# A change to a kernel

A Trainium2 kernel in raw Bass. Each change is traced through the code before it is run; then its result is given, and at the end why.

## The inputs

From the reference program:

~~~python
kernel_name = 'mk_gps_d2_gnn_r16_a771d1'
~~~

The reference program's inputs, by name, type and shape:

~~~text
x: float32 [625, 1024]
src: int32 [20000]
dst: int32 [20000]
edge_type_8: int32 [20000]
L0_gnn_weight: float32 [8, 1024, 1024]
L0_gnn_root: float32 [1024, 1024]
L0_gnn_bias: float32 [1024]
L0_gnn_w_gate: float32 [2048, 1024]
L0_gnn_b_gate: float32 [1024]
L0_mix_Wq: float32 [1024, 1024]
L0_mix_bq: float32 [1024]
L0_mix_Wk: float32 [1024, 1024]
L0_mix_bk: float32 [1024]
L0_mix_Wv: float32 [1024, 1024]
L0_mix_bv: float32 [1024]
L0_mix_Wo: float32 [1024, 1024]
L0_mix_bo: float32 [1024]
L0_ffn_q_nw: float32 [255, 1024]
L0_ffn_q_nb: float32 [255]
L0_ffn_q_w1: float32 [256, 1024, 16]
L0_ffn_q_b1: float32 [256, 16]
L0_ffn_q_w2: float32 [256, 16, 1024]
L0_ffn_q_b2: float32 [256, 1024]
L0_ffn_k_nw: float32 [255, 1024]
L0_ffn_k_nb: float32 [255]
L0_ffn_k_w1: float32 [256, 1024, 16]
L0_ffn_k_b1: float32 [256, 16]
L0_ffn_k_w2: float32 [256, 16, 1024]
L0_ffn_k_b2: float32 [256, 1024]
L0_ffn_v_nw: float32 [255, 1024]
L0_ffn_v_nb: float32 [255]
L0_ffn_v_w1: float32 [256, 1024, 16]
L0_ffn_v_b1: float32 [256, 16]
L0_ffn_v_w2: float32 [256, 16, 1024]
L0_ffn_v_b2: float32 [256, 1024]
L0_ffn_f_nw: float32 [255, 1024]
L0_ffn_f_nb: float32 [255]
L0_ffn_f_w1: float32 [256, 1024, 16]
L0_ffn_f_b1: float32 [256, 16]
L0_ffn_f_w2: float32 [256, 16, 1024]
L0_ffn_f_b2: float32 [256, 1024]
L1_gnn_W: float32 [1024, 1024]
L1_gnn_b: float32 [1024]
L1_mix_Wq: float32 [1024, 1024]
L1_mix_bq: float32 [1024]
L1_mix_Wk: float32 [1024, 1024]
L1_mix_bk: float32 [1024]
L1_mix_Wv: float32 [1024, 1024]
L1_mix_bv: float32 [1024]
L1_mix_Wo: float32 [1024, 1024]
L1_mix_bo: float32 [1024]
L1_ffn_index_b: int32 [128]
L1_ffn_index_t: int32 [128]
L1_ffn_sw1: float32 [512, 1024]
L1_ffn_sb1: float32 [512]
L1_ffn_sw2: float32 [512, 1024]
L1_ffn_sb2: float32 [512]
L1_ffn_sw3: float32 [1024, 512]
L1_ffn_sb3: float32 [1024]
L1_ffn_s_ln_g: float32 [512]
L1_ffn_s_ln_b: float32 [512]
L1_ffn_sg_w: float32 [1, 1024]
L1_ffn_sg_b: float32 [1]
L1_ffn_eg_w: float32 [8, 1024]
L1_ffn_eg_b: float32 [8]
L1_ffn_exp_bias: float32 [8]
L1_ffn_ew1: float32 [8, 512, 1024]
L1_ffn_eb1: float32 [8, 512]
L1_ffn_ew2: float32 [8, 512, 1024]
L1_ffn_eb2: float32 [8, 512]
L1_ffn_ew3: float32 [8, 1024, 512]
L1_ffn_eb3: float32 [8, 1024]
L1_ffn_sel_ln_g: float32 [512]
L1_ffn_sel_ln_b: float32 [512]
~~~

## The kernel

This version passes the check below. Parts that the changes do not touch are left out, as marked.

~~~python
from contextlib import ExitStack
import concourse.bass as bass
from concourse import mybir
F32 = mybir.dt.float32
F32R = mybir.dt.float32r
F16 = mybir.dt.float16
I32 = mybir.dt.int32
U32 = mybir.dt.uint32
ALU = mybir.AluOpType
ACT = mybir.ActivationFunctionType
AX = mybir.AxisListType
N = 625
NT = 5
TP = 628
TH = 314
D = 1024
KD = 8
NE = 20000
EJ = 160
# ... lines 20 to 22 left out
ROWS = [128, 128, 128, 128, 113]
# ... lines 24 to 31 left out
class Lane:
    def __init__(self, sem, soft=False):
        self.sem, self.n, self.steps, self.passed, self.soft = sem, 0, [], {}, soft
    def wait(self, *tickets):
        for sem, v in flat(tickets):
            k = id(sem)
            if self.passed.get(k, 0) < v:
                self.passed[k] = v
                self.steps.append(lambda e, s=sem, v=v: e.wait_ge(s, v))
    def do(self, fn, *tickets):
        self.wait(*tickets)
        self.n += 1
        self.steps.append(lambda e: fn(e).then_inc(self.sem, 1))
        return (self.sem, self.n)
# ... lines 46 to 49 left out
        before, sem, ticket = slot.next(self)
# ... lines 51 to 54 left out
        before, sem, ticket = slot.next(self)
# ... lines 56 to 75 left out
class Chain:
    def __init__(self, sem, dsem, flag, ready, lanes, entry):
        self.sem, self.dsem, self.flag, self.ready, self.lanes, self.entry = sem, dsem, flag, ready, lanes, entry
# ... lines 79 to 85 left out
    def queue(self):
        for lane in self.lanes:
            lane.wait(self.ready)
            lane.steps.append(lambda e, lane=lane: self.run(e, lane))
    def run(self, e, lane):
        v = self.value[id(lane)] = e.value_load(self.flag, min_val=0, max_val=1)
        with e.If(v > 0):
            for sem, n in flat(self.entry):
                e.wait_ge(sem, n)
            base = dmas = 0
# ... lines 96 to 104 left out
            e.wait_ge(self.sem, base)
        e.end_ifs()
    def steps(self, e, lane, steps, base, dmas, i):
        d = 0
        for k, (l, fn, is_dma) in enumerate(steps):
            d += is_dma
            if l is lane:
                e.wait_ge(self.sem, base + k)
# ... lines 113 to 125 left out
class Carve:
    def __init__(self, mem, start, end):
        self.mem, self.at, self.end = mem, start, end
    def both(self, words):
        at = slice(self.at, self.at + words)
        self.at += words
        assert self.at <= self.end
        return self.mem.f[:, at], self.mem.r[:, at]
    def __call__(self, words, dt=F32):
        f, r = self.both(words)
        return r if dt is F32R else f if dt is F32 else f.bitcast(dt)
# ... lines 137 to 145 left out
        before = (c.sem, c.n) if c.n else None
# ... lines 147 to 153 left out
        self.sem, self.size, self.have, self.at = sem, size, {False: [], True: []}, {False: 0, True: 0}
# ... lines 155 to 162 left out
def tt(L, out, a, b, op, *w):
    return L.do(lambda e: e.tensor_tensor(out, a, b, op), *w)
def ts(L, out, a, s1, op0, *w, s2=None, op1=None):
    if op1 is None:
        return L.do(lambda e: e.tensor_scalar(out, a, s1, None, op0=op0), *w)
    return L.do(lambda e: e.tensor_scalar(out, a, s1, s2, op0=op0, op1=op1), *w)
def stt(L, out, a, s, b, op0, op1, *w):
    return L.do(lambda e: e.scalar_tensor_tensor(out, a, s, b, op0=op0, op1=op1), *w)
def cpy(L, out, a, *w):
    return L.do(lambda e: e.tensor_copy(out, a), *w)
def acopy(L, out, a, *w):
    return L.do(lambda e: e.copy(out, a), *w)
def act(L, out, a, f, *w, bias=0.0, scale=1.0, accum=None):
    return L.do(lambda e: e.activation(out, a, f, bias=bias, scale=scale, accum_out=accum), *w)
def red(L, out, a, op, *w):
    return L.do(lambda e: e.tensor_reduce(out, a, axis=AX.X, op=op), *w)
def recip(L, out, a, *w):
    return L.do(lambda e: e.reciprocal(out, a), *w)
def mset(L, out, v, *w):
    return L.do(lambda e: e.memset(out, v), *w)
def mm(L, out, lhsT, rhs, start, stop, report=False):
    fn = lambda e: e.matmul(out, lhsT, rhs, start=start, stop=stop)
    if report:
        return L.do(fn)
    L.quiet(fn)
def tr(L, out, in_, ident, report=False):
# ... lines 189 to 192 left out
class Kernel:
    def __init__(self, nc, ctx, I, out, upto):
        self.nc, self.ctx, self.I, self.out, self.upto = nc, ctx, I, out, upto
        sem = lambda n: ctx.enter_context(nc.semaphore(n))
        self.V, self.A, self.T, self.P, self.S = [Lane(sem("count_" + n), n == "gpsimd") for n in
                                                  ("vector", "scalar", "tensor", "gpsimd", "sync")]
        self.sem = sem
# ... lines 200 to 206 left out
        self.Y = sb("Y", 10240)
        self.G = sb("G", 14336)
        self.C = sb("C", 2200)
        self.ps = ctx.enter_context(nc.psum_tensor("ps", [128, 8, 512], F32))
        self.cpos = 0
        self.bank = [None] * 8
# ... lines 213 to 216 left out
        self.due, self.turn, self.share = [], 0, 0
# ... lines 218 to 221 left out
    def const(self, words, dt=F32):
        c = Carve(self.C, self.cpos, 2200)
        a = c(words, dt)
        self.cpos = c.at
        return a
# ... lines 227 to 242 left out
    def split(self):
        s, d = self.inload.pop(0)
        hi = self.ring.r[:, s * 4096:s * 4096 + 2048]
        raw = self.ring[:, s * 4096 + 2048:(s + 1) * 4096]
        lo = self.ring.r[:, s * 4096 + 2048:(s + 1) * 4096]
        a = acopy(self.A, hi, raw, d)
        n = 2048 - self.share
        v = [tt(self.V, lo[:, :n], raw[:, :n], hi[:, :n], ALU.subtract, a)]
        if self.share:
            v.append(tt(self.P, lo[:, n:], raw[:, n:], hi[:, n:], ALU.subtract, a))
        self.inring.append((hi, lo, v, s))
    def prep(self, n):
        while self.load():
            pass
        while self.inload and len(self.inring) < n:
            self.split()
    def pop(self, ahead=2):
        self.prep(1 + ahead)
        return self.inring.pop(0)
# ... lines 262 to 268 stand in the diff
        self.iota = self.const(320, F16)
        self.iotap = self.const(1)
# ... lines 271 to 299 stand in the diff
        self.ready = ts(P, self.valid, self.tok1, float(N), ALU.is_le, w, pads)
    def stats(self, x, M, st, mv, *w):
        V = self.V
        V.wait(*w)
        a = V.do(lambda e: e.bn_stats(st[:M, 0:6], x[:M, 0:512]))
        b = V.do(lambda e: e.bn_stats(st[:M, 6:12], x[:M, 512:1024]))
        return V.do(lambda e: e.bn_aggr(mv[:M, 0:2], st[:M, 0:12].rearrange("p (a b) -> p a b", a=2)), b)
    def newton(self, r, v, eps, tmp, *w):
        V = self.V
        a = stt(V, tmp, v, eps, r, ALU.add, ALU.mult, *w)
        a = stt(V, tmp, tmp, -0.5, r, ALU.mult, ALU.mult, a)
# ... lines 311 to 333 stand in the diff
            T.wait(self.bank[b])
            for k in range(4):
                pe = tr(T, self.ps[:, b, k * 128:k * 128 + M], src[:M, (4 * q + k) * 128:(4 * q + k + 1) * 128],
                        self.ident[:M, :M], report=k == 3)
            p = self.ps[:, b, :].rearrange("p (b c) -> p b c", c=128)[:, :, :M]
            c = (slice(None), slice(4 * q, 4 * q + 4), slice(t * 128, t * 128 + M))
            a = acopy(self.A, hi[c], p, pe)
            v = tt(self.V, lo[c], p, hi[c], ALU.subtract, a)
            self.bank[b] = v
            out += [a, v]
        return out
    def defer(self, n, fn):
        self.due.append([n, fn])
    def tick(self):
        for d in self.due:
            d[0] -= 1
        while self.due and self.due[0][0] <= 0:
            self.due.pop(0)[1]()
    def product(self, h, groups, stat, evac, banks, *w, after=None, piece=None, need=None):
        T = self.T
        def unit(g, t, chunk):
            hi, lo, v, s = chunk
# ... lines 356 to 364 left out
            for kk in range(4):
                xh, xl = stat(g * 4 + kk)
                xh, xl = xh[:, t * 128:t * 128 + M], xl[:, t * 128:t * 128 + M]
# ... lines 368 to 396 left out
    def joint(self, units):
        chunks = {}
        for t in range(NT):
            for i, unit in enumerate(units):
                for g in range(2):
                    if t == 0:
                        chunks[i, g] = self.pop(0)
# ... lines 404 to 406 left out
        self.prep(2)
    def bcast(self, dst, src, slot, *w):
        return self.S.dma(slot, dst, src.partition_broadcast(128), *w)
    def xk(self, base):
        hi = base.r[:, 0:KD * TP].rearrange("p (k t) -> p k t", k=KD)
        lo = base.r[:, KD * TP:2 * KD * TP].rearrange("p (k t) -> p k t", k=KD)
        return hi, lo
    def input_tiles(self, XN, S0, st, mvs):
        V, A, P, S, G = self.V, self.A, self.P, self.S, self.G
        xh, xl = self.xk(self.X)
        x = [self.Y[:, 5160 + t * D:5160 + (t + 1) * D] for t in range(4)] + [G[:, 0:D]]
        xn = [G[:, (1 + t) * D:(2 + t) * D] for t in range(NT)]
# ... lines 419 to 437 stand in the diff
        xh, xl = self.xk(self.X)
        Yh = Y.r[:, 0:2560].rearrange("p (t c) -> p t c", t=NT)
        Yl = Y.r[:, 2560:5120].rearrange("p (t c) -> p t c", t=NT)
        u = Y[:, 5120:10240].rearrange("p (t c) -> p t c", t=NT)
        m = Carve(G, 0, 13312)
        cb = [m(NT * TP, F32R).rearrange("p (s c) -> p s c", s=NT) for _ in range(2)]
        Aa = m(NT * TP).rearrange("p (s c) -> p s c", s=NT)
        cs = m(640)
        m = Carve(G, m.at, 13312)
        stg = [m(TP, F32R) for _ in range(4)]
        bc = G[:, 13312:14336]
        sb = self.slot()
        stat = lambda k: (xh[:, k, :], xl[:, k, :])
        bw = self.bcast(bc, I["gb"], sb, mixdone)
        uw = [[None] * 2 for _ in range(NT)]
# ... lines 453 to 459 stand in the diff
        for h in range(2):
            self.gemm(h, 2, stat, evroot, [0, 1, 2, 3, 4])
            next(build)
        z = mset(P, cs[:, TP:640], 0.0, mixdone)
# ... lines 464 to 489 left out
        def count_C(r):
            nonlocal csr
            T.wait(csw[r], self.bank[7])
            for t in range(NT):
                pe = mm(T, self.ps[:, 7, 2 * t:2 * t + 2], cs[:, t * 128:(t + 1) * 128], self.one2, True, True,
                        report=t == NT - 1)
# ... lines 496 to 604 left out
        V, A, P, T = self.V, self.A, self.P, self.T
# ... lines 606 to 637 left out
        V, T = self.V, self.T
# ... lines 639 to 667 left out
    def route(self, dec, dw, R, keep, m, *w):
        V, T = self.V, self.T
# ... lines 670 to 701 left out
        self.bank[7] = [b, topw, manyw]
# ... lines 703 to 726 left out
        self.bank[7] = [iw, b]
        L = Ls.rearrange("p (g l) -> p g l", g=16)
        Lw = tt(V, L, self.iota[:, 1:17].unsqueeze(1).to_broadcast([128, 16, 16]),
                lc.unsqueeze(2).to_broadcast([128, 16, 16]), ALU.is_equal, b)
        R.update(many=many, manyw=manyw, idx=idx.bitcast(U32), iw=iw, L=L, Lw=Lw, leaf=leafi.bitcast(U32), liw=liw,
                 leafi=leafi, top=top, topw=topw)
        yield
    def leaves(self, trees, rows, rowsw, m, mh, mb, gelu, free, piece):
        V, A, P, T, S = self.V, self.A, self.P, self.T, self.S
# ... lines 736 to 747 left out
        xw, tw, hw, pw, bw, many = {}, {}, {}, {}, {}, {}
        last = {}
        rd = last.get
        def biases(k):
            f, lo, hi = b1[k % 2]
# ... lines 753 to 762 left out
        def trans(i):
# ... lines 764 to 766 left out
            T.wait(self.bank[0], self.bank[1], xw[i])
# ... lines 768 to 773 left out
            for b, e in ((0, w[3]), (1, pe)):
                p = self.ps[:, b, :].rearrange("p (k n) -> p k n", k=4)
                ks = slice(4 * b, 4 * b + 4)
# ... lines 777 to 781 left out
        def first(i):
            j, k, g = i % 2, i // 16, i % 16
            R = trees[k][1]
# ... lines 785 to 787 left out
            T.wait(v, tw[i], bw[k], self.bank[2])
            sel = self.id16[:16, g:g + 1].to_broadcast([16, 128])
# ... lines 790 to 812 left out
        def flip(i):
            j = i % 2
            T.wait(self.bank[3], hw[i])
            for s in range(2):
                pe = tr(T, self.ps[:, 3, s * 128:(s + 1) * 128], hx[j][:, s * 128:(s + 1) * 128], self.ident,
                        report=s == 1)
            last["hx", j] = pe
            h, l = ht[j]
            p = self.ps[:, 3, 0:256].rearrange("p (s n) -> p s n", s=2)
            a = acopy(A, h, p, pe, rd(("ht", j)), free)
            self.bank[3] = pw[i] = tt(V, l, p, h, ALU.subtract, a)
# ... lines 824 to 861 left out
    def many_tokens(self, trees, rows, gelu, *w):
        V, A, P, T = self.V, self.A, self.P, self.T
        name = trees[0][0]
        top, flag, ready = trees[0][1]["top"], self.const(1, I32), [R["topw"] for _, R, _, _ in trees]
        for _, R, _, _ in trees[1:]:
            ready = tt(V, top, top, R["top"], ALU.max, ready)
        ready = ts(V, flag, top, 128.0, ALU.is_gt, ready)
# ... lines 869 to 874 left out
        st = m(1024)
# ... lines 876 to 878 left out
        I = self.I
        ps = self.ps
        ch = Chain(self.sem("many_" + name), self.sem("many_dma_" + name), flag[0:1, 0:1], ready, self.lanes, w)
        ch.part()
        for t in range(NT):
            M = ROWS[t]
            ch.dma(A, lambda e, i, t=t, M=M: e.dma_start(st[:M, :], rows[t * 128:t * 128 + M, :]))
            def flip(e, i, M=M):
                for k in range(KD):
                    r = e.transpose(ps[:, k // 4, (k % 4) * 128:(k % 4) * 128 + M], st[:M, k * 128:(k + 1) * 128],
                                    self.ident[:M, :M])
                return r
# ... lines 891 to 893 left out
        for name, R, out, _ in trees:
            self.many_in_tree(ch, name, R, out, gelu, xT, w1, w2, b1, tmp, hx, acc, hT, mask, leaf, cur)
        ch.queue()
    def many_in_tree(self, ch, name, R, out, gelu, xT, w1, w2, b1, tmp, hx, acc, hT, mask, leaf, cur):
        V, A, T, I, ps = self.V, self.A, self.T, self.I, self.ps
# ... lines 899 to 909 left out
        for t in range(NT):
# ... lines 911 to 917 left out
            def flip(e, i, M=M):
                for s in range(2):
                    r = e.transpose(ps[:, 1, s * 128:s * 128 + M], hx[:M, s * 128:(s + 1) * 128], self.ident[:M, :M])
                return r
# ... lines 922 to 946 left out
        V = self.V
# ... lines 948 to 963 left out
    def prep_rows(self, tree, hi, lo, stg, free, done):
        P, S, T = self.P, self.S, self.T
        name, R, src, srcw = tree
        a, b = stg
        ready = None
        for t in range(NT + 1):
# ... lines 970 to 972 left out
            if t < NT:
# ... lines 974 to 977 left out
                ready = tt(P, a[:M, :], a[:M, :], b[:M, :], ALU.add, d, g)
            yield
    def attention(self, v, kw, qw, XF, xfw, YD, yt, free, unit):
        V, A, P, T, S = self.V, self.A, self.P, self.T, self.S
        X, Y, G = self.X, self.Y, self.G
        qh, ql = self.xk(Y)
        kh, kl = self.xk(G)
        name, R, src, srcw = v
# ... lines 986 to 1008 left out
        def scores(t):
# ... lines 1010 to 1013 left out
            for k in range(KD):
# ... lines 1015 to 1019 left out
                for th in range(2):
                    r = slice(th * TH, th * TH + TH)
                    pe = mm(T, self.ps[:M, b0 + th, 0:TH], ql[:, k, c], kh[:, k, r], False, k == KD - 1,
                            report=k == KD - 1 and th == 1)
# ... lines 1024 to 1039 left out
        def flip(t):
            M = ROWS[t]
            c = slice(t * 128, t * 128 + M)
            T.wait(self.bank[6], self.bank[7], pw[t])
            for j in range(NT):
                pe = tr(T, self.ps[:ROWS[j], 6 + j // 4, (j % 4) * 128:(j % 4) * 128 + M],
                        Pm[t % 3][:M, j * 128:j * 128 + ROWS[j]], self.ident[:M, :M], report=j >= 3)
            pfree[t % 3] = pe
            p = self.ps[:, 6, :].rearrange("p (j c) -> p j c", j=4)[:, :, :M]
            p4 = self.ps[:113, 7, 0:M]
            a = acopy(A, qh[:, 0:4, c], p, pe, dead[t])
            b = acopy(A, qh[:113, 4, c], p4)
            d = tt(V, ql[:, 0:4, c], p, qh[:, 0:4, c], ALU.subtract, a)
            e = tt(V, ql[:113, 4, c], p4, qh[:113, 4, c], ALU.subtract, b)
            self.bank[6] = self.bank[7] = [a, b, d, e]
            ptw[t] = [a, b, d, e]
        yw, self.ydw = [None] * NT, []
        yfree = [None] * 3
        def values(t):
# ... lines 1059 to 1076 left out
            st = self.store(A, self.slot(), YD[r0, :], yn[i][:M, :], a)
# ... lines 1078 to 1101 left out
    def gnn1(self, xready, x2, S2, aw, free, after):
        V, A, P, T, S, I = self.V, self.A, self.P, self.T, self.S, self.I
        G, Y = self.G, self.Y
        xh, xl = self.xk(self.X)
        at = [G.r[:, i * 3140:(i + 1) * 3140].rearrange("p (s c) -> p s c", s=NT) for i in range(2)]
        hh = [Y.r[:, i * 2560:(i + 1) * 2560].rearrange("p (t c) -> p t c", t=NT) for i in range(2)]
        bc = G[:, 6280:7304]
        tmp = [G[:, 7304:7816], G[:, 7816:8328]]
        bw = self.bcast(bc, I["g1b"], self.slot(), free)
# ... lines 1111 to 1116 left out
        def evh(h, t, p, pe):
# ... lines 1118 to 1123 left out
            b = act(A, hh[0][:M, t, :], x, ACT.Copy, a, self.dinvw, read, (T.sem, T.n), scale=dv[:M, t:t + 1])
# ... lines 1125 to 1152 left out
        V, A = self.V, self.A
# ... lines 1154 to 1162 left out
    def moe_index(self, m, *w):
        V, P, T, S, I = self.V, self.P, self.T, self.S, self.I
        ii, f = self.const(2, I32), self.const(8)
        eq, lt = m(128), m(128)
        gi, si = self.const(1, I32), self.const(1, I32)
        sl = [self.slot() for _ in range(2)]
        d = [S.dma(sl[0], ii[:, 0:1], I["ib"], *w), S.dma(sl[1], ii[:, 1:2], I["it"], *w)]
        q = lambda i: f[:, i:i + 1]
        a = cpy(V, f[:, 0:2], ii, d, (V.sem, V.n))
        b = ts(V, q(2), q(0), 0.0, ALU.is_lt, a)
        b = tt(V, q(0), q(0), q(2), ALU.add, b)
        b = ts(V, q(2), q(0), 0.0, ALU.is_equal, b)
        c = ts(V, q(3), q(1), 0.0, ALU.is_lt, b)
        c = stt(V, q(1), q(3), float(N), q(1), ALU.mult, ALU.add, c)
        d = ts(V, q(3), q(1), 0.0, ALU.is_ge, c)
        d = tt(V, q(2), q(2), q(3), ALU.mult, d)
        d = ts(V, q(3), q(1), float(N) - 1, ALU.is_le, d)
        d = tt(V, q(2), q(2), q(3), ALU.mult, d)
        e = ts(V, q(4), q(1), 0.0, ALU.max, d, s2=float(N) - 1, op1=ALU.min)
        g = cpy(V, gi, q(4), e)
        g6 = ts(V, q(6), q(2), -100000.0, ALU.mult, g, s2=100000.0, op1=ALU.add)
        g7 = tt(V, q(7), q(6), q(1), ALU.add, g6)
        yield
        T.wait(g7, self.bank[7])
        pe = tr(T, self.ps[:, 7, 0:128], q(7).to_broadcast([128, 128]), self.ident, report=True)
        h = ts(V, eq, self.ps[:, 7, 0:128], q(1), ALU.is_equal, pe)
        self.bank[7] = h
        k = ts(V, lt, self.iota[:, 0:128], self.iotap, ALU.is_lt, h)
        k = tt(V, eq, eq, lt, ALU.mult, k)
        k = red(V, q(5), eq, ALU.max, k)
        k = ts(V, q(5), q(5), 100000.0, ALU.mult, k)
        k = tt(V, q(5), q(5), q(4), ALU.add, k)
        k = tt(V, si, q(5), q(6), ALU.add, k)
        self.moe = gi.bitcast(U32), g, si.bitcast(U32), k
        yield
    def ffn1(self, x3, xw, X3, x3d, XN3, xn3d, out, free):
        V, A, P, T, S, I = self.V, self.A, self.P, self.T, self.S, self.I
        xh, xl = self.xk(self.X)
# ... lines 1201 to 1208 left out
        sc, oh = m(10), m(8)
        ti = m(1, I32)
        f = m(8)
        mv, st = m(8), m(12)
        m2 = Carve(self.G, 5120, 14336)
        hi, lo = [m2(D, F32R).rearrange("p (k n) -> p k n", k=KD) for _ in range(2)]
        bs1, bs2, bg, bb = m2(512), m2(512), m2(512), m2(512)
# ... lines 1216 to 1219 left out
        bw = {}
# ... lines 1221 to 1229 left out
        sel = {}
        def gates():
            a = acopy(A, gw[2], gw[0], gwd)
            b = tt(V, gw[1], gw[0], gw[2], ALU.subtract, a)
            T.wait(b, sel["xm"], self.bank[7])
# ... lines 1235 to 1268 left out
        def ev2(h, t, p, pe):
# ... lines 1270 to 1275 left out
            def flip():
                T.wait(c, self.bank[7])
                for k in range(4):
                    pe = tr(T, self.ps[:, 7, k * 128:k * 128 + M], x[:, k * 128:(k + 1) * 128], self.ident[:M, :M],
                            report=k == 3)
                sfree[i] = pe
                pp = self.ps[:, 7, :].rearrange("p (k n) -> p k n", k=4)[:, :, :M]
                cs = slice(t * 128, t * 128 + M)
                d = acopy(A, sth[:, :, cs], pp, pe, free)
                self.bank[7] = tt(V, stl[:, :, cs], pp, sth[:, :, cs], ALU.subtract, d)
                shw[t] = self.bank[7]
# ... lines 1287 to 1329 left out
        def after(g, t):
            if (g, t) == (1, 2):
                sel["xm"] = self.split_T(osel, 128, 0, hi, lo, gxm)
                sel["xmread"] = (T.sem, T.n)
# ... lines 1334 to 1356 left out
        def flip():
            T.wait(zw, self.bank[7])
            for k in range(4):
                pe = tr(T, self.ps[:, 7, k * 128:(k + 1) * 128], h1[:, k * 128:(k + 1) * 128], self.ident,
                        report=k == 3)
            pp = self.ps[:, 7, :].rearrange("p (k n) -> p k n", k=4)
            d = acopy(A, zt[0], pp, pe)
            sel["z"] = self.bank[7] = tt(V, zt[1], pp, zt[0], ALU.subtract, d)
# ... lines 1365 to 1377 left out
        for e in range(8):
# ... lines 1379 to 1384 left out
            for c in range(2):
                bk = 2 * (e % 3) + c
                wh, wl, v, s = self.pop()
                T.wait(v, sel["z"], self.bank[bk])
                for k in range(4):
# ... lines 1390 to 1392 left out
                    pe = mm(T, self.ps[:, bk, :], zt[1][:, k, :], wh[:, n], False, k == 3, report=k == 3)
# ... lines 1394 to 1397 left out
                else:
                    ow[c] = stt(V, acc, self.ps[:, bk, :], oh[:, e:e + 1], acc, ALU.mult, ALU.add, pe, ow[c],
# ... lines 1400 to 1402 left out
    def load_edges(self, *w):
        S, I = self.S, self.I
        m = Carve(self.G, 6400, 8192)
        e = [m(EJ, I32) for _ in range(3)]
        sl = [self.slot() for _ in range(3)]
# ... lines 1408 to 1414 stand in the diff
    def rank_edges(self):
        V, P, T, S = self.V, self.P, self.T, self.S
        G = self.G
        src, dst, typ = self.edges
        word, addr, b5 = self.word, self.addr, self.b5
        O = G[:, 0:3200].bitcast(F16)
        L = G[:, 3200:6400].bitcast(F16)
        m = Carve(G, 6880, 8192)
        sh, bi = m(EJ, I32), m(EJ, I32)
        bf = m(EJ // 2, F16)
# ... lines 1425 to 1427 left out
        self.SORT = self.dram("SORT", [128 * NCH, 1], I32)
        fill = self.G[:, 3200:3400].bitcast(I32)
        f = mset(P, fill, 1023 * 128, self.ready, self.rfreeY)
# ... lines 1431 to 1433 left out
        b = ts(V, sh, src, 127, ALU.bitwise_and)
        c = tt(V, word, word, sh, ALU.bitwise_or, a, b)
        a = ts(V, bi, src, 7, ALU.logical_shift_right)
        b = stt(V, bi, bi, 8.0, typ, ALU.mult, ALU.add, a)
        c = cpy(V, bf, bi, b)
# ... lines 1439 to 1447 stand in the diff
        for i in range(1, 10):
            a = tt(V, L4[:, :, i, :], L4[:, :, i - 1, :], O4[:, :, i - 1, :], ALU.add, a, o)
            if i % 3 == 0:
                yield
# ... lines 1452 to 1454 left out
        a = cpy(V, T16, T32, a)
        T.wait(a, self.bank[7])
        mm(T, self.ps[:, 7, 0:40], self.tri, T16, True, True)
        pe = mm(T, self.ps[:, 7, 64:104], self.ones16, T16, True, True, report=True)
        m = Carve(self.Y, 5160, 10240)
        P2 = m(640).rearrange("p (J b) -> p J b", b=40)
        R = m(1600)
        rank, ri, r7 = m(EJ), m(EJ, I32), m(EJ, I32)
        a = cpy(V, P2[:, 0, :], self.ps[:, 7, 0:40], pe, self.rfreeY)
        z = red(V, self.most, self.ps[:, 7, 64:104], ALU.max)
        self.bank[7] = [a, z]
# ... lines 1466 to 1493 left out
        self.scattered = [x.ticket() for x in sl]
        self.ranked = [d, o, a]
        yield
    def build_C(self, cb, m, *free):
        V, A, P, T = self.V, self.A, self.P, self.T
# ... lines 1499 to 1502 left out
        do = [m(TP // 2, F16) for _ in range(6)]
# ... lines 1504 to 1513 left out
        def hots(k):
            r, s = k // NT, k % NT
            hot[k] = []
            for c in range(5):
                i = (5 * k + c) % 6
                col = (s * 8 + r) * 5 + c
# ... lines 1520 to 1537 left out
    def many_edges(self, *w):
        V, A, P, T = self.V, self.A, self.P, self.T
        m = Carve(self.G, 0, 8192)
        wi, bt = m(EJ, I32), m(EJ, I32)
        ws, wd, bf, me = m(EJ), m(EJ), m(EJ), m(EJ)
        cur = m(1)
        so, do = m(64, F16), m(TP // 2, F16)
# ... lines 1545 to 1565 left out
        for j in range(EC):
            def hot(e, i, j=j):
                e.tensor_scalar(so, self.iota[:, 0:128], ws[:, j:j + 1], me[:, j:j + 1], op0=ALU.is_equal, op1=ALU.mult)
                return e.tensor_scalar(do, self.iota[:, 0:TP], wd[:, j:j + 1], None, op0=ALU.is_equal)
            def mul(e, i, j=j):
                e.matmul(self.ps[:, 5, 0:TH], so, do[:, 0:TH], start=j == 0, stop=j == EC - 1)
                return e.matmul(self.ps[:, 6, 0:TH], so, do[:, TH:TP], start=j == 0, stop=j == EC - 1)
            ch.step(V, hot)
            ch.step(T, mul)
        ch.step(A, lambda e, i: e.copy(ct.rearrange("p (a b) -> p a b", a=2), self.ps[:, 5:7, 0:TH]))
# ... lines 1576 to 1580 left out
    def pads(self, base, *w):
        v = base.r[:, 0:2 * KD * TP].rearrange("p (a b) -> p a b", b=TP)[:, :, N:TP]
        return cpy(self.P, v, self.zero.unsqueeze(2).to_broadcast([128, 2 * KD, TP - N]), *w)
    def mix(self, name, sin, sinw, sout, layer, xready, yfree, mfree, piece, keepx=None, post=None, feed=None):
        nc, V, A, T, S = self.nc, self.V, self.A, self.T, self.S
        I = self.I
# ... lines 1587 to 1595 stand in the diff
        tmp = [tm[:, 0:512], tm[:, 512:1024]]
        bc, bcr = m.both(1024)
        bqc = m(8)
        tq = m(TP).rearrange("p (a b) -> p a b", a=2)
        Kt = Y[:, 0:2560].rearrange("p (t c) -> p t c", t=5)
        Vt = Y[:, 2560:2560 + 2600].rearrange("p (t j c) -> p t j c", t=5, j=4)
# ... lines 1602 to 1608 stand in the diff
        kread = None
        bfree = mfree
        nt = 0
        for h in range(2):
            kw, vw = [None] * 5, [None] * 5
            bk = self.bcast(bc[:, 0:512], I[name + "bk"][0:1, h * 512:(h + 1) * 512], sl, bfree)
            def evk(h, t, p, pe):
# ... lines 1616 to 1618 left out
                x = tt(V, a, p, bc[:M, 0:512], ALU.add, pe, bk, tfree)
                y = ts(V, b, a, 0.0, ALU.min, x)
                z = act(A, b, b, ACT.Exp, y)
                kw[t] = stt(V, Kt[:M, t, :], a, 0.0, b, ALU.max, ALU.add, z, kread, yfree)
                tfree[0] = tfree[1] = kw[t]
                return x
            stat = lambda k: (xh[:, k, :], xl[:, k, :])
# ... lines 1626 to 1629 left out
            def evv(h, t, p, pe):
# ... lines 1631 to 1634 left out
                vw[t] = tt(V, Vt[:M, t, :, 0:128], p.rearrange("p (j c) -> p j c", j=4),
                           bc[:M, 512:1024].rearrange("p (j c) -> p j c", j=4), ALU.add, pe, bv, z2, kread)
# ... lines 1637 to 1643 left out
            for jj in range(4):
                j = h * 4 + jj
                bb = 5 + jj % 3
                T.wait(kw, vw, self.bank[bb])
                for t in range(NT):
                    M = ROWS[t]
                    pe = mm(T, self.ps[:, bb, 0:130], Kt[:M, t, jj * 128:(jj + 1) * 128], Vt[:M, t, jj, :],
                            t == 0, t == NT - 1, report=t == NT - 1)
                last = None
# ... lines 1653 to 1669 stand in the diff
        nw = [None, None]
        rfree = [tfree[0], bfree]
        ofw = [[None, None] for _ in range(8)]
        ow = [[None, None] for _ in range(8)]
        def attend(j, th):
# ... lines 1675 to 1709 stand in the diff
                b0 = 2 * i
                for k in range(KD):
                    if k == 4 and j:
                        attend(j - 1, 0)
                    if k == 6 and j:
                        attend(j - 1, 1)
                        piece()
                    if k in (1, 5) and 6 <= j < 8:
                        scale((j - 6) * 2 + k // 5, 0)
                    if k in (3, 7) and 6 <= j < 8:
                        scale((j - 6) * 2 + k // 7, 1)
                    T.wait(v, xready, self.bank[b0], self.bank[b0 + 1])
                    wh = hi[:, k * 256 + jj * 128:k * 256 + jj * 128 + 128]
                    wl = lo[:, k * 256 + jj * 128:k * 256 + jj * 128 + 128]
                    for th in range(2):
                        sl_ = slice(th * TH, (th + 1) * TH)
                        o = self.ps[:, b0 + th, 0:TH]
                        mm(T, o, wh, xh[:, k, sl_], k == 0, False)
                        mm(T, o, wh, xl[:, k, sl_], False, False)
                    for th in range(2):
                        sl_ = slice(th * TH, (th + 1) * TH)
                        pe = mm(T, self.ps[:, b0 + th, 0:TH], wl, xh[:, k, sl_], False, k == KD - 1,
                                report=k == KD - 1 and th == 1)
                p = self.ps[:, b0:b0 + 2, 0:TH]
                a = ts(V, tq, p, bqc[:, j:j + 1], ALU.add, pe, tq0, tqfree, s2=0.0, op1=ALU.min)
                r = act(A, qt[i], p, ACT.Relu, a, qfree[i], bias=bqc[:, j:j + 1])
                e = act(A, tq, tq, ACT.Exp, a)
# ... lines 1737 to 1742 stand in the diff
        def tail(g, t):
# ... lines 1744 to 1752 stand in the diff
        sbuf = [q.rearrange("p a b -> p (a b)")[:, 0:512] for q in (qt[0], tq)]
        sfree = [qfree[0], tqfree]
        ofree = [None, None]
        bo = self.bcast(bc2, I[name + "bo"], sl)
        n = 0
# ... lines 1758 to 1780 left out
def program(nc, ins, out, upto=99):
    ctx = ExitStack()
    with ctx:
        K = Kernel(nc, ctx, ins, out, upto)
        I = ins
# ... lines 1786 to 1814 left out
        V, A, T, P, S = K.V, K.A, K.T, K.P, K.S
        K.consts()
        XN = K.dram("XN", [N, D])
        S0 = K.dram("S0", [N, D])
# ... lines 1819 to 1838 stand in the diff
                next(rk[0])
        xw = K.xw
        sw = K.mix("m0", S0, K.s0w, S1, 0, xw, [K.ready], [K.ready], lambda: next(rk[0], None), feed=feed)
        for _ in rk[0]:
            pass
        mixdone = [sw, (T.sem, T.n), (V.sem, V.n), (A.sem, A.n)]
# ... lines 1845 to 1851 stand in the diff
            a = K.ffn_norm(x1, xf, M, sts[:, 12 * (t % 2):12 * (t % 2) + 12], mv8[:, 8 * t:8 * t + 8], w)
            xfd.append(K.store(A, K.slot(), XF[t * 128:t * 128 + M, :], xf[:M, :], a))
            def flip():
                xfw[t] = K.split_T(xf, M, t, xh, xl, a, K.xdead)
            K.defer(4, flip)
        K.gnn0(xw, S1, sw, XN, mixdone, post)
        now = lambda: [(L.sem, L.n) for L in (V, A, T, P)]
        gated = now()
        K.share = 512
        mt, mk = Carve(K.G, 0, 10048), Carve(K.G, 10048, 14336)
        R = {n: {} for n in "qkvf"}
        dec = {n: K.decide("f" + n, xh, xl, xfw, mt, gated) for n in "qkv"}
# ... lines 1864 to 1875 left out
        prep = {}
# ... lines 1877 to 1938 left out
        nw = [None] * NT
# ... lines 1940 to 1943 left out
        def flip(t):
            x2t[t] = K.split_T(xn2[t], ROWS[t], t, xh, xl, nw[t], free) + [zx]
# ... lines 1946 to 1955 left out
        mfree = free
# ... lines 1957 to 1960 left out
        xfr = [mfree, mfree]
        def post(t, w):
# ... lines 1963 to 1966 left out
            xn = K.G[:, 5120 + i * D:6144 + i * D]
            a = K.norm(x3[t], xn, M, sts[:, 12 * i:12 * i + 12], mv8[:, 8 * t:8 * t + 8], w, xfr[i])
            x3d.append(K.store(P, K.slot(), X3[t * 128:t * 128 + M, :], x3[t][:M, :], w))
            st = K.store(P, xs[i], XN3[t * 128:t * 128 + M, :], xn[:M, :], a)
            xn3d.append(st)
            def flip():
# ... lines 1973 to 1979 stand in the diff
        S.wait(K.stores)
        with nc.Block() as block:
            block.sync(S.run)
            block.vector(V.run)
# ... lines 1984 to 1986 left out
def layout(i):
# ... lines 1988 to 1994 left out
    def edges(e, pad):
        return np.concatenate([e, np.full(128 * EJ - NE, pad, e.dtype)]).reshape(EJ, 128).T
# ... lines 1997 to 2050 left out
~~~

## The check

Each version is built for the chip and then run in the instruction-level simulator with its race detector on. The run must end, and the outputs must be finite and agree with the reference within bounds. A version can fail by a data race, a semaphore race, a deadlock, NaN or inf, wrong values, a read of memory that it has not written, or a refusal by the build. The simulator fills memory that was never written with NaN and refuses most reads of bytes that still belong to an earlier tile.

## Change 1, to the kernel above

~~~diff
--- before.py
+++ after.py
@@ -262,7 +262,7 @@
     def consts(self):
         V, P = self.V, self.P
         m = Carve(self.G, 6880, 8192)
-        it, row, col, s0 = m(128, I32), m(640, I32), m(1, I32), m(512, I32)[:8, :]
+        it, row, col, s0 = m(128, I32), m(640, I32), m(1, I32), self.Y[:16, 0:1024].bitcast(I32)
         self.ident = self.const(128)
         self.tri = self.const(64, F16)
         self.ones16 = self.const(64, F16)
@@ -271,29 +271,27 @@
         self.eps = self.const(1)
         self.eps0 = self.const(1)
         self.zero = self.const(1)
-        self.ones = self.const(2)
         self.one2 = self.const(2)
-        self.sel = self.const(512, F32R)
+        self.sel = self.const(1024, F32R)
         self.id16 = self.const(16, F32R)
         self.valid = self.const(5)
         self.tok1 = self.const(5)
+        mset(P, self.eps, 1e-5)
         p = P.do(lambda e: e.iota(it, [[1, 128]], base=0, channel_multiplier=-1))
+        self.identw = ts(P, self.ident, it, 0.0, ALU.is_equal, p)
         q = P.do(lambda e: e.iota(row, [[1, 640]], base=0, channel_multiplier=0))
         r = P.do(lambda e: e.iota(col, [[1, 1]], base=0, channel_multiplier=1))
-        ts(P, self.ident, it, 0.0, ALU.is_equal, p)
-        ts(P, self.tri, it, 0.0, ALU.is_gt)
+        ts(P, self.tri, it, 0.0, ALU.is_gt, p)
         cpy(P, self.iota, row, q)
         cpy(P, self.iotap, col, r)
         mset(P, self.ones16, 1.0)
-        mset(P, self.eps, 1e-5)
         mset(P, self.eps0, 1e-30)
-        mset(P, self.ones, 1.0)
         mset(P, self.one2, 1.0)
         self.inv = self.const(40).rearrange("p (r t) -> p r t", r=8)
         self.deg = self.const(20).rearrange("p (a t) -> p a t", a=4)
         pads = self.pads(self.X, mset(P, self.zero, 0.0))
-        s1 = P.do(lambda e: e.iota(s0, [[2, 4], [1, 2], [0, 64]], base=0, channel_multiplier=-1), (P.sem, P.n))
-        ts(P, self.sel[:8, :], s0, 0.0, ALU.is_equal, s1)
+        s1 = P.do(lambda e: e.iota(s0, [[8, 2], [1, 8], [0, 64]], base=0, channel_multiplier=-1), (P.sem, P.n))
+        ts(P, self.sel[:16, :], s0, 0.0, ALU.is_equal, s1)
         ts(P, self.id16[:16, :], it[:16, 0:16], 0.0, ALU.is_equal)
         for t in range(NT):
             w = ts(P, self.tok1[:, t:t + 1], self.iotap, 128.0 * t + 1, ALU.add, r)
@@ -311,23 +309,21 @@
         return stt(V, r, tmp, 1.5, r, ALU.add, ALU.mult, a)
     def root(self, mv, M, w):
         return act(self.A, mv[:M, 2:3], mv[:M, 1:2], ACT.Sqrt, w, bias=self.eps[:M, :])
+    def norm_scale(self, mv, w):
+        V = self.V
+        q = [mv[:, i] for i in range(4)]
+        a = recip(V, q[3], q[2], w)
+        a = self.newton(q[3], q[1], 1e-5, q[2], a)
+        return stt(V, q[2], q[0], -1.0, q[3], ALU.mult, ALU.mult, a)
+    def norm_apply(self, x, out, M, mv, w):
+        return act(self.A, out[:M, :], x[:M, :], ACT.Identity, w, bias=mv[:M, 2:3], scale=mv[:M, 3:4])
     def norm(self, x, out, M, st, mv, *w):
-        V = self.V
-        q = lambda i: mv[:M, i:i + 1]
         a = self.root(mv, M, self.stats(x, M, st, mv, *w))
-        a = recip(V, q(3), q(2), a)
-        a = self.newton(q(3), q(1), 1e-5, q(2), a)
-        a = stt(V, q(2), q(0), -1.0, q(3), ALU.mult, ALU.mult, a)
-        return act(self.A, out[:M, :], x[:M, :], ACT.Identity, a, bias=q(2), scale=q(3))
-    def scale_rows(self, x, out, M, mv, w):
-        V = self.V
-        c = recip(V, mv[:M, 3:4], mv[:M, 2:3], w)
-        c = self.newton(mv[:M, 3:4], mv[:M, 1:2], 1e-5, mv[:M, 2:3], c)
-        return ts(V, out[:M, :], x[:M, :], mv[:M, 0:1], ALU.subtract, c, s2=mv[:M, 3:4], op1=ALU.mult)
+        return self.norm_apply(x, out, M, mv, self.norm_scale(mv[:M, 0:4].rearrange("p (f t) -> p f t", t=1), a))
     def split_T(self, src, M, t, hi, lo, *w, banks=(5, 6, 7)):
         T = self.T
         out = []
-        T.wait(self.ready, *w)
+        T.wait(self.identw, *w)
         for q in range(2):
             b = banks[self.turn % len(banks)]
             self.turn += 1
@@ -419,19 +415,46 @@
         ld, nw, self.xw, self.s0w, self.xnw = [], [None] * NT, [None] * NT, [], []
         for t in range(NT):
             ld.append(S.dma(self.slot(), x[t][:ROWS[t], :], self.I["x"][t * 128:t * 128 + ROWS[t], :]))
-            if t < 4:
+            if t in (1, 2):
                 self.load()
-        def norm(t):
+        mv = [mvs[:, 4 * t:4 * t + 4] for t in range(NT)]
+        all_ = mvs.rearrange("p (t f) -> p f t", f=4)
+        z = mset(V, mvs, 1.0)
+        rt, sc = {}, {}
+        def stats(t):
+            s = self.stats(x[t], ROWS[t], st[:, 12 * (t % 2):12 * (t % 2) + 12], mv[t], ld[t], z)
+            rt[t] = act(A, mv[t][:ROWS[t], 2:3], mv[t][:ROWS[t], 1:2], ACT.Sqrt, s, self.identw,
+                        bias=self.eps[:ROWS[t], :])
+        def scale(*ts_):
+            a = self.norm_scale(all_[:, :, ts_[0]:ts_[-1] + 1], [rt[t] for t in ts_])
+            for t in ts_:
+                nw[t] = self.norm_apply(x[t], xn[t], ROWS[t], mv[t], a)
+        def flip(t):
+            self.xw[t] = self.split_T(xn[t], ROWS[t], t, xh, xl, nw[t])
+        def put(t):
             M = ROWS[t]
             r = slice(t * 128, t * 128 + M)
-            nw[t] = self.norm(x[t], xn[t], M, st[:, 12 * (t % 2):12 * (t % 2) + 12], mvs[:, 4 * t:4 * t + 4], ld[t],
-                              self.ready)
             self.xnw.append(self.store(A, self.slot(), XN[r, :], xn[t][:M, :], nw[t]))
             a = tt(P, x[t][:M, :], x[t][:M, :], xn[t][:M, :], ALU.add, nw[t])
             self.s0w.append(self.store(P, self.slot(), S0[r, :], x[t][:M, :], a))
-        def flip(t):
-            self.xw[t] = self.split_T(xn[t], ROWS[t], t, xh, xl, nw[t])
-        return norm, flip
+        stats(0)
+        scale(0)
+        stats(1)
+        flip(0)
+        self.share = 1024
+        self.prep(1)
+        scale(1)
+        stats(2)
+        flip(1)
+        self.prep(2)
+        stats(3)
+        scale(2, 3)
+        self.prep(3)
+        stats(4)
+        scale(4)
+        self.prep(4)
+        self.share = 0
+        return flip, put
     def gnn0(self, xready, S1, S1w, XN, mixdone, post):
         V, A, P, T, S, I = self.V, self.A, self.P, self.T, self.S, self.I
         Y, G = self.Y, self.G
@@ -453,7 +476,7 @@
         def evroot(h, t, p, pe):
             M = ROWS[t]
             c = slice(h * 512, (h + 1) * 512)
-            uw[t][h] = tt(V, u[:M, t, c], p, bc[:M, c], ALU.add, pe, bw, mixdone)
+            uw[t][h] = tt(V, u[:M, t, c], p, bc[:M, c], ALU.add, pe, bw, mixdone, self.scattered)
             return uw[t][h]
         many = self.many_edges([(L.sem, L.n) for L in self.lanes if L.n] + [self.stores[-8:]])
         build = self.build_C(cb, Carve(G, 10060, 13312), mixdone)
@@ -1408,7 +1431,7 @@
         self.edges = e
         self.edgew = [S.dma(sl[i], e[i], I[n], *w) for i, n in enumerate(("src", "dst", "typ"))]
         self.word = self.const(EJ, I32)
-        self.addr = self.const(EJ, I32)
+        self.addr = self.Y[:, 10048:10048 + EJ].bitcast(I32)
         self.b5 = self.const(EJ, I32)
         self.most = self.const(1)
         self.flagC = self.const(1, I32)
@@ -1439,9 +1462,11 @@
         d = ts(V, b5, bi, 5.0, ALU.mult)
         yield
         O3 = O.rearrange("p (j b) -> p j b", b=40)
-        o = tt(V, O3, bf.unsqueeze(2).to_broadcast([128, EJ, 40]),
-               self.iota[:, 0:40].unsqueeze(1).to_broadcast([128, EJ, 40]), ALU.is_equal, c, self.ready, self.rfreeY)
-        yield
+        for j in range(0, EJ, 32):
+            o = tt(V, O3[:, j:j + 32, :], bf[:, j:j + 32].unsqueeze(2).to_broadcast([128, 32, 40]),
+                   self.iota[:, 0:40].unsqueeze(1).to_broadcast([128, 32, 40]), ALU.is_equal, c, self.ready,
+                   self.rfreeY)
+            yield
         O4 = O.rearrange("p (J i b) -> p J i b", i=10, b=40)
         L4 = L.rearrange("p (J i b) -> p J i b", i=10, b=40)
         a = mset(V, L4[:, :, 0, :], 0.0, fw)
@@ -1587,9 +1612,9 @@
         piece = piece or (lambda: None)
         xh, xl = self.xk(self.X)
         Y, G = self.Y, self.G
-        m = Carve(G, 8192, 14336)
+        m = Carve(G, 8128, 14336)
         kvb = m(1024).rearrange("p (j c) -> p j c", j=8)
-        ks8 = m(64).rearrange("p (j c) -> p j c", j=8)
+        ks = m(192).rearrange("p (j c) -> p j c", j=8)
         bc2 = m(1024)
         qt = [m(TP).rearrange("p (a b) -> p a b", a=2) for i in range(2)]
         tm, tmr = m.both(1024)
@@ -1602,7 +1627,7 @@
         sl = self.slot()
         slq = self.slot()
         tq0 = S.dma(slq, bqc, I[name + "bq"], mfree)
-        z1 = mset(V, G[:, 8192:8192 + 1088], 0.0, mfree, (V.sem, V.n), (A.sem, A.n))
+        z1 = mset(self.P, G[:, 8128:8128 + 1216], 0.0, mfree, (V.sem, V.n), (A.sem, A.n))
         z2 = None
         kvt = [None] * 8
         tfree = [mfree, mfree]
@@ -1653,17 +1678,15 @@
                 for q in range(2):
                     r = slice(q * 64, q * 64 + 64)
                     a = cpy(V, kvb[r, j, r], self.ps[r, bb, r], pe, z1)
-                    c = (j % 4) * 2 + q
-                    b = cpy(V, ks8[r, j, c:c + 1], self.ps[r, bb, 128:129], z1)
+                    c = 8 + (j % 4) * 2 + q
+                    b = cpy(V, ks[r, j, c:c + 1], self.ps[r, bb, 128:129], z1)
                 self.bank[bb] = b
                 kvt[j] = b
                 piece()
             kread = pe
         oh, ol = self.xk(self.Y)
         of = self.Y[:, KD * TP:2 * KD * TP].rearrange("p (k t) -> p k t", k=KD)
-        rn = bc[:8, 0:TP].rearrange("p (a b) -> p a b", a=2)
-        rnh = tmr[:8, 0:TP].rearrange("p (a b) -> p a b", a=2)
-        rnl = bcr[:8, 0:TP].rearrange("p (a b) -> p a b", a=2)
+        rn, rnh, rnl = bc[:16, 0:TH], tmr[:16, 0:TH], bcr[:16, 0:TH]
         qw = [None, None]
         qfree = [None, None]
         tqfree = None
@@ -1675,35 +1698,36 @@
             i, g, jj = j % 2, j // 4, j % 4
             q = qt[i][:, th, :]
             T.wait(qw[i], kvt[j], self.bank[6])
-            if jj == 0:
-                T.wait(self.bank[4 + th])
-            pn = mm(T, self.ps[:8, 4 + th, 0:TH], ks8[:, j, :], q, jj == 0, jj == 3, report=True)
+            if jj == 0 and th == 0:
+                T.wait(self.bank[4])
+            pn = mm(T, self.ps[:16, 4, 0:TH], ks[:, j, 8 - 8 * th:24 - 8 * th], q, jj == 0 and th == 0,
+                    jj == 3 and th == 1, report=True)
             pe = mm(T, self.ps[:, 6, 0:TH], kvb[:, j, :], q, True, True, report=True)
             ofw[j][th] = self.bank[6] = acopy(A, of[:, j, th * TH:(th + 1) * TH], self.ps[:, 6, 0:TH], pe, kread)
             if th == 1:
                 qfree[i] = pe
             if jj == 3 and th == 1:
-                p = self.ps[:8, 4:6, 0:TH]
-                a = ts(V, rn, p, 1e-6, ALU.max if layer == 0 else ALU.add, pn, rfree)
-                self.bank[4] = self.bank[5] = a
+                a = ts(V, rn, self.ps[:16, 4, 0:TH], 1e-6, ALU.max if layer == 0 else ALU.add, pn, rfree)
+                self.bank[4] = a
                 b = recip(V, rn, rn, a)
                 c = acopy(A, rnh, rn, b)
                 nw[g] = tt(V, rnl, rn, rnh, ALU.subtract, c)
         def scale(j, th):
             g, jj = j // 4, j % 4
-            sel = self.sel[:8, jj * 128:(jj + 1) * 128]
+            sel = self.sel[:16, th * 512 + jj * 128:th * 512 + (jj + 1) * 128]
             o = of[:, j, th * TH:(th + 1) * TH]
             b = 7 if g == 0 else 5 + (2 * j + th) % 3
             T.wait(nw[g], self.bank[b])
-            mm(T, self.ps[:, b, 0:TH], sel, rnh[:, th, :], True, False)
-            pe = mm(T, self.ps[:, b, 0:TH], sel, rnl[:, th, :], False, True, report=True)
+            mm(T, self.ps[:, b, 0:TH], sel, rnh, True, False)
+            pe = mm(T, self.ps[:, b, 0:TH], sel, rnl, False, True, report=True)
             rfree[0] = pe
             a = tt(V, o, o, self.ps[:, b, 0:TH], ALU.mult, pe, ofw[j][th])
             self.bank[b] = a
             b = acopy(A, oh[:, j, th * TH:(th + 1) * TH], o, a)
             ow[j][th] = tt(V, ol[:, j, th * TH:(th + 1) * TH], o, oh[:, j, th * TH:(th + 1) * TH], ALU.subtract, b)
+        T.wait(self.ready)
         for c4 in range(4):
-            hi, lo, v, s = self.pop()
+            hi, lo, v, s = self.pop(0)
             for jj in range(2):
                 j = c4 * 2 + jj
                 i = j % 2
@@ -1737,6 +1761,7 @@
                 qw[i] = tt(V, qt[i], qt[i], tq, ALU.add, r, e)
                 tqfree = qw[i]
                 self.bank[b0] = self.bank[b0 + 1] = [a, r]
+                self.prep(1 + jj)
                 piece()
             self.wfree[s] = pe
         self.xkdone = (T.sem, T.n)
@@ -1744,9 +1769,9 @@
             if g == 0 and t == 0:
                 attend(7, 0)
                 attend(7, 1)
-            if g == 0 and t >= 3:
-                for i in range(4):
-                    scale(2 * t - 2 + i // 2, i % 2)
+            if g == 0 and t:
+                for i in ((0, 1, 2), (3, 4, 5), (6, 7), ())[t - 1]:
+                    scale(4 + i // 2, i % 2)
         sw = []
         sls = [self.slot() for _ in range(2)]
         slo = [self.slot() for _ in range(2)]
@@ -1819,20 +1844,18 @@
         S1 = K.dram("S1", [N, D])
         xh, xl = K.xk(K.X)
         sts = K.const(24)
-        mvs = K.const(20)
-        norm, flip = K.input_tiles(XN, S0, sts, mvs)
+        mv8 = K.const(40)
+        flip, put = K.input_tiles(XN, S0, sts, mv8[:, 0:20])
         K.load_edges()
-        norm(0)
-        K.prep(1)
-        norm(1)
-        flip(0)
         rk = []
         def feed(k, t):
-            if k == 1 and t < 3:
-                norm(t + 2)
-            if k == 2 and t < 4:
-                flip(t + 1)
+            if k == 2 and t < 3:
+                flip(t + 2)
+            if k == 3 and t < 3:
+                put(t)
             if k == 0 and t == 4:
+                put(3)
+                put(4)
                 K.rfreeY = [K.xnw, K.s0w, (T.sem, T.n)]
                 rk.append(K.rank_edges())
             if t == 4:
@@ -1845,7 +1868,6 @@
         X1, XF, YD = [K.dram(n, [N, D]) for n in ("X1", "XF", "YD")]
         Q = {n: K.dram("F" + n, [N, D]) for n in "qkvf"}
         x1d, xfd, xfw = [], [], [None] * NT
-        mv8 = K.const(40)
         def post(t, x1, xf, w):
             M = ROWS[t]
             x1d.append(K.store(A, K.slot(), X1[t * 128:t * 128 + M, :], x1[:M, :], w))
@@ -1973,7 +1995,7 @@
                 x3t[t] = K.split_T(xn, M, t, xh, xl, a, K.xkdone) + [K.zx]
                 xfr[i] = [st, (T.sem, T.n)]
             K.defer(3, flip)
-        mi = K.moe_index(Carve(K.G, 7304, 8192), mfree)
+        mi = K.moe_index(Carve(K.G, 7304, 8128), mfree)
         x3w = K.mix("m1", SX, gd, None, 1, x2t, gd, mfree, lambda: next(mi, None), keepx=x3, post=post)
         free = now()
         K.ffn1(x3, x3t, X3, x3d, XN3, xn3d, out, free)
~~~

### Trace

1. Hunks in order.
 - `consts`: `s0` moves to `Y[:16, 0:1024]`, `ones` goes, `sel` grows to 1024 words, `eps` is set first, and `identw` is a new ticket.
 - Norm helpers are split into `norm_scale` and `norm_apply`; `scale_rows` goes; `split_T` waits `identw`.
 - `input_tiles` runs all norms early, with `share` 1024 and `prep(4)`; `flip` and `put` are returned.
 - `evroot` also waits `self.scattered`; `addr` moves to `Y[10048:10208]`.
 - The one-hot `O` is built in five slices, each with a yield.
 - `mix` carves G from 8128, `ks` is [128, 8, 24], `z1` is on P, the norm sums share bank 4, `sel` is 16 rows, `prep` is staged, and the `scale` calls in `tail` move.
 - `program`: `mv8` is made early, `feed` changes, and `moe_index` ends at 8128.

2. Const space. ident 128, tri 64, ones16 64, iota 320, iotap 1, eps/eps0/zero 3, one2 2, sel 1024, id16 16, valid and tok1 10, inv 40, deg 20 give 1692. `sts` 24 and `mv8` 40 give 1756; `word`, `b5`, `most` and `flagC` give 2078. `moe_index` adds 2+8+1+1, giving 2090, and each `many_tokens` call adds 1. The cap is 2200, so the printed users fit with about 110 words left. Any hidden `const` calls cannot be counted.

3. Was `eps` or `ident` ready when first read? P order is mset `eps` (1), iota `it` (2), `ident` (3, the `identw` ticket). `rt[t]` on A waits `self.identw`, and T waits it in `split_T`. A count of 3 covers all three instructions.

4. Who lost the wait on `self.ready`? `norm` used to make V wait it, and `split_T` made T wait it. V now meets it in `evk`: `tfree = [mfree, mfree]` with `mfree = [K.ready]`. That is before `rank_edges`, which is created at k = 0, t = 4, after `evk` has run for earlier tiles. `O` also names `self.ready`. T reads the X pads, `xh[:, k, sl_]` up to 628 columns, only after `T.wait(self.ready)`. K and V read `t*128:t*128+M`, ending at 625.

5. `s0` in Y: the x tiles start at 5160. `Kt` writes Y 0:2560 after `yfree` = `[K.ready]`, and `ready` is a later P ticket than the `sel` read. No overlap is left open.

6. Early norms. `z = mset(V, mvs, 1.0)` precedes all `bn_stats` through the ticket `z`. For tile 4, partitions 113 to 127 keep 1.0, so the 128-partition reciprocal and newton read written finite data. `all_[:, :, 2:4]` gives four [128, 2] views; newton uses `q[2]` as temp, then `q[2] = -mean*rstd`. `norm_apply` reads columns 2 and 3 of its own tile after `a`. `st` alternates: `stats(2)` rewrites half 0 after V has waited `rt[0]` and `rt[1]`, and `stats(4)` comes after `scale(2, 3)`. Both are ordered.

7. `put` on P adds in place into `x[t]` after `nw[t]`, the last reader on A. `rfreeY` is taken after `put(3)` and `put(4)`. Flips run at k = 2 for tiles 2, 3, 4 when t = 0, 1, 2, earlier than each tile is needed; 0 and 1 are already done. The `xw` list is the same mutated object.

8. Ring: `prep(4)` needs four slots, and `joint` already holds four popped chunks at t = 0. Could the new `prep(1 + jj)` load over the chunk in use, before `self.wfree[s] = pe`? `joint` calls `pop(0)` repeatedly, each calling `load()`, with earlier chunks still unfreed, so `load` has to respect popped slots; its body is left out.

9. `mix` space: 8128 + 1024 + 192 = 9344, bc2 10368, qt 11624, tm 12648, bc 13672, bqc 13680, tq 14308, under 14336. `z1` clears 8128 to 9344, exactly `kvb` and `ks`. It is on P; V's copies wait `z1`, and T waits `kvt[j]`, so the zeros are ordered transitively. GpSimd touches only SBUF there.

10. Indices. Entries lie at `c = 8 + 2*jj + q`. For th = 0 the slice 8:24 puts them in rows 0 to 7; for th = 1 the slice 0:16 puts them in rows 8 to 15. The other rows receive zeros. `sel[p, a*512 + b*64 + x]` is 1 where 8a + b = p; column `th*512 + jj*128` starts b = 2jj in half a = th, hence rows 8th + 2jj + q. They match.

11. Accumulation in bank 4: start only at jj = 0, th = 0. The Trainium skill's PSUM page says a start clears the bank's bits for the written quadrant and later writes add where bits are set. All eight matmuls write the same 16 rows and columns, so one group is right. For j = 4 T waits `bank[4] = a`; the output gemm's t = 4 does likewise through the bank's ticket.

12. `rn` reuse: `attend(7, 1)` rewrites `rn` after `rfree`, whose element 0 is the last group-0 `scale` matmul. `rnl` lies on `rn`, in place on V after `c`. In `tail`, t = 1, 2, 3 issue 3 + 3 + 2 = 8 scales covering j = 4 to 7; `nw[1]` is set at t = 0. Banks 5 to 7 carry their own tickets.

13. `addr` at Y 10048: `of` and `ol` end at 10048, and x ends at 9256. `u` reaches 10240, but `evroot` now waits the scatter DMAs. Rank's printed Y carve ends at 5160 + 640 + 1600 + 480 = 7880.

14. Could the four extra yields push rank's Y work past `of` (Y 5024 on), which A writes from j = 1? Four nexts come in `feed` and eight after the kv products, then one at j = 0. Nine yields cover through the `L4` loop, so the `P2` copy falls on about the tenth next. The remaining yields, and whether h = 1 calls `piece` inside its products, are left out. This is possible, not shown.

15. `scale_rows` and `self.ones` have no printed caller left; hidden lines cannot be judged. `moe_index` uses 7304 to 7560, below 8128.

16. Weighing: every printed path closes. The riskiest new access is the bank 4 sum with shifted `ks` slices, closed by the `z1` span and the single start. The remaining doubt is rank's pacing against `of`, which would be a data race. The forecast is a pass.

Verdict before the run: it passes the check (chance of passing: 70 in 100).

### Result

The version passed the check.

## Why change 1 passed

A near version failed with a data race:

~~~text
RaceCondition: Single-core race (core 0)
WRITE(Y) without proper synchronization with prior op READ(Y) that updates dma_soft_6 to 16, but this WRITE only waited on dma_soft_6 >= 0.
Prior Instruction I-10095 :  PL DMACopy out=[dt.int32@SORT_set:[[1, 25600], [1, 1]]] in=[dt.int32@C_set+1756:[[2200, 128], [1, 1]], dt.uint32@Y_set+10048:[[10240, 128], [1, 1]], R[Pool_val_25599_10093]] queue=qPoolDynamic mode=Copy oob_is_err=False cce_op=AluOpType.bypass single_packet=False ant_dge_precooked=False  update:S[dma_soft_6]+=16
[cut]
~~~

From that version to this one:

~~~diff
--- before.py
+++ after.py
@@ -477,5 +477,5 @@
             M = ROWS[t]
             c = slice(h * 512, (h + 1) * 512)
-            uw[t][h] = tt(V, u[:M, t, c], p, bc[:M, c], ALU.add, pe, bw, mixdone)
+            uw[t][h] = tt(V, u[:M, t, c], p, bc[:M, c], ALU.add, pe, bw, mixdone, self.scattered)
             return uw[t][h]
         many = self.many_edges([(L.sem, L.n) for L in self.lanes if L.n] + [self.stores[-8:]])
~~~

The riskiest move is `self.addr = self.Y[:, 10048:10048 + EJ].bitcast(I32)`, words 10048 to 10207. In `gnn0`, `u = Y[:, 5120:10240]` gives tile 4 words 9216 to 10239, and its h = 1 half starts at 9728, so `evroot` overwrites `addr` there.

The last readers of `addr` are the scatter DMAs to `SORT` on the Pool queue. `mixdone` holds `sw` and the T, V and A counts, so it names no scatter ticket. `self.scattered = [x.ticket() for x in sl]` does, and `rank_edges` is drained by `for _ in rk[0]:` before `gnn0` is called.

The near version lacked only that argument. Its message names the prior READ at `Y_set+10048`, signalled by `dma_soft_6` to 16, against a WRITE of Y that waited for 0. The writer is cut; it is likely the `evroot` add for t = 4, h = 1. In the kernel before the change `addr` was `self.const(EJ, I32)` in C, so the same `evroot` line touched no scatter operand.

The deciding rule comes from the code and the message; the Trainium skill agrees that a DMA is finished only at its full semaphore count.

The `ks` slices, the single start in bank 4 and the `sel` rows also recount correctly.

On a chip. No chip run of this version is shown, and a pass in the simulator leaves that open.

The trace in hindsight. The forecast was right. Step 13 decided it: it found that `u` reaches 10240 over `addr` and that `evroot` waits for the scatters. Step 16 ranked the bank 4 sum above that access, although the near version failed at the latter. Step 2's 1756 is confirmed by `C_set+1756`, where `word` begins.

Step 8 rested on the left-out body of `load`, step 11's output gemm on left-out lines of `product`, and step 14's four nexts in `feed` partly on left-out lines. The pass settles these doubts for the simulator, including the pacing of rank's Y work against `of` and the unseen callers in step 15.

To carry over. When a DMA's index buffer moves from private space into a shared one, find every later writer of those words and check that it comes, by its own waits or through another engine's, after the DMA's own completion, since compute counts alone do not cover it.
